# A change to a kernel

A Trainium2 kernel in raw Bass. Each change is traced through the code before it is run; then its result is given, and at the end why.

## The inputs

From the reference program:

~~~python
kernel_name = 'mk_flamingo_gated_d4_seqx_r4_a23e6f'
~~~

The reference program's inputs, by name, type and shape:

~~~text
x: float32 [8, 256, 256]
ctx_1024: float32 [8, 256, 256]
mask_BxS2_bf1: bool [8, 256]
g_xattn: float32 [4]
g_ffn: float32 [4]
L0_ffn_w_gate: float32 [704, 256]
L0_ffn_w_up: float32 [704, 256]
L0_ffn_w_down: float32 [256, 704]
L1_xattn_Wq: float32 [256, 1024]
L1_xattn_Wk: float32 [256, 1024]
L1_xattn_Wv: float32 [256, 1024]
L1_xattn_Wo: float32 [1024, 256]
L1_xattn_bo: float32 [256]
L1_ffn_gate_W: float32 [8, 256]
L1_ffn_w1_e: float32 [8, 256, 1024]
L1_ffn_w3_e: float32 [8, 256, 1024]
L1_ffn_w2_e: float32 [8, 1024, 256]
L1_ffn_w1_s: float32 [8, 256, 128]
L1_ffn_w3_s: float32 [8, 256, 128]
L1_ffn_w2_s: float32 [8, 128, 256]
L2_xattn_W_out: float32 [256, 256]
L2_xattn_b_out: float32 [256]
L2_ffn_w_gate: float32 [768, 256]
L2_ffn_w_up: float32 [768, 256]
L2_ffn_w_down: float32 [256, 768]
L3_ffn_w_gate: float32 [1024, 256]
L3_ffn_w_up: float32 [1024, 256]
L3_ffn_w_down: float32 [256, 1024]
~~~

## The kernel

This version passes the check below. Parts that the changes do not touch are left out, as marked.

~~~python
from contextlib import ExitStack
import concourse.bass as bass
from concourse import mybir
P = 128
F32 = mybir.dt.float32
F32R = mybir.dt.float32r
BF16 = mybir.dt.bfloat16
U32 = mybir.dt.uint32
I32 = mybir.dt.int32
I16 = mybir.dt.int16
U16 = mybir.dt.uint16
U8 = mybir.dt.uint8
# ... lines 13 to 15 left out
B, S, D = 8, 256, 256
TILES = B * S // P
KD = D // P
# ... lines 19 to 33 left out
class Core:
    def __init__(self, nc, ctx):
        self.nc, self.ctx, self.carriers = nc, ctx, 0
    def sb(self, name, shape, dt=F32):
        return self.ctx.enter_context(self.nc.sbuf_tensor(name, shape, dt))
    def sem(self, name):
        return self.ctx.enter_context(self.nc.semaphore(name))
# ... lines 41 to 51 left out
class Stage:
# ... lines 53 to 59 left out
    def sb(self, name, shape, dt=F32):
        return self.ctx.enter_context(self.nc.sbuf_tensor(f"{self.name}_{name}", shape, dt))
    def ps(self, name, shape, dt=F32):
        return self.ctx.enter_context(self.nc.psum_tensor(f"{self.name}_{name}", shape, dt))
# ... lines 64 to 80 left out
def schedule(eng, n, steps):
    most = max(lag for lag, _ in steps)
    def turn(u, par):
        for lag, step in steps:
            if not isinstance(u, int) or 0 <= u - lag < n:
                step(u - lag, (par - lag) % 2)
    first = most + 2 + most % 2
# ... lines 88 to 100 left out
class Norm:
    def __init__(self, core, st, slots=2):
        self.core, self.nc, self.slots = core, core.nc, slots
# ... lines 104 to 118 left out
    def gpsimd_rstd(self, pool, t, par):
        nc = self.nc
        pool.wait_ge(self.var_ready, t + 1)
        nc.gpsimd.tensor_tensor(self.rstd[:, par:par + 1], self.mv[:, par, 1:2], self.core.eps[:, :],
                                ALU.add).then_inc(self.eps_added, 1)
# ... lines 124 to 135 left out
    def gpsimd_rstd_two(self, pool, t):
        nc, s = self.nc, t % self.slots
        pool.wait_ge(self.var_ready, t + 2)
        nc.gpsimd.tensor_tensor(self.rstd[:, s:s + 2], self.mv[:, s:s + 2, 1],
                                self.core.eps[:, :].broadcast_to([P, 2]), ALU.add).then_inc(self.eps_added, 2)
# ... lines 141 to 156 left out
class Banks:
    def __init__(self, st, name, n):
        self.n = n
        self.ps = [st.ps(f"{name}{k}", [P, 512]) for k in range(n)]
        self.filled = [st.sem(f"{name}{k}_filled") for k in range(n)]
        self.empty = [st.sem(f"{name}{k}_empty") for k in range(n)]
class Walk:
    def __init__(self, banks, eng):
        self.banks, self.eng = banks, eng
# ... lines 166 to 172 left out
        for _ in range(uses):
            self.use()
    def fill(self):
        k, n = use = self.use()
        if not isinstance(n, int) or n > 1:
            self.eng.wait_ge(self.banks.empty[k], n - 1)
        return self.banks.ps[k], self.banks.filled[k], use
    def drain(self):
        use = self.use()
        self.when_filled(use)
        return self.banks.ps[use[0]], self.banks.empty[use[0]]
    def when_filled(self, use):
        self.eng.wait_ge(self.banks.filled[use[0]], use[1])
    def when_read(self, use):
        self.eng.wait_ge(self.banks.empty[use[0]], use[1])
    def when_all_read(self):
        for k in range(self.banks.n):
            self.eng.wait_ge(self.banks.empty[k], self.base[k] + self.count[k])
    def loop(self, i, per):
        each = [len(range(k, per, self.banks.n)) for k in range(self.banks.n)]
        before = [b + c for b, c in zip(self.base, self.count)]
# ... lines 194 to 198 left out
class KeysValues:
    PER = 8
    ALL = B * PER
    RING = 4
    def __init__(self, nc, core, ins, ctx):
# ... lines 204 to 208 left out
        st = Stage(nc, ctx, "kv")
# ... lines 210 to 215 left out
        self.stored = [st.sem(f"stored{j}") for j in range(self.RING)]
        self.last = {}
# ... lines 218 to 225 left out
        if bank in self.last:
            pe.wait_ge(self.kept, self.last[bank] + 1)
        self.last[bank] = u
# ... lines 229 to 264 left out
    def all_stored(self, sp):
        for j in range(self.RING):
            sp.wait_ge(self.stored[j], 16 * ((self.ALL - self.PER) // self.RING))
# ... lines 268 to 283 left out
def stage_fast_attention(nc, core, ins):
# ... lines 285 to 287 left out
    with ExitStack() as ctx:
        first = Norm(core, Stage(nc, ctx, "load"), 4)
        st = Stage(nc, ctx, "fa")
# ... lines 291 to 295 left out
        mx, nb = st.sb("mx", [P, 2, KD]), st.sb("nb", [P, 2, KD])
# ... lines 297 to 322 left out
        def _(pe):
# ... lines 324 to 332 left out
            def score(b):
                pe.wait_ge(first.done, 2 * b + 2)
# ... lines 335 to 459 left out
class Fp4:
# ... lines 461 to 463 left out
    def __init__(self, nc, st, name, width, once=False):
        self.nc, self.width, self.nb = nc, width, width // self.BLOCK
        nb = self.nb
# ... lines 467 to 474 left out
        self.step = st.sem(f"{name}_step")
# ... lines 476 to 480 left out
    def find_max(self, dve, n, src):
        self.nc.vector.tensor_reduce(self.amax[:, :], self.blocks(src), AX.X, ALU.max, apply_absolute_value=True
                                     ).then_inc(self.step, 1)
    def find_scale(self, dve, n):
        dve.wait_ge(self.step, n * self.STEPS + 1)
        self.nc.vector.tensor_scalar(self.scale[:, :], self.amax[:, :], -1.0 / 6.0, -1e-12, ALU.mult, ALU.min
                                     ).then_inc(self.step, 1)
    def invert(self, dve, n):
        dve.wait_ge(self.step, n * self.STEPS + 2)
        self.nc.vector.reciprocal(self.rscale[:, :], self.scale[:, :]).then_inc(self.step, 1)
    def shrink(self, dve, n):
        dve.wait_ge(self.step, n * self.STEPS + 3)
        self.nc.vector.tensor_scalar(self.shrunk[:, :], self.rscale[:, :], 2.0 ** -24 - 1.0, None, ALU.mult
                                     ).then_inc(self.step, 1)
    def divide(self, dve, n, src):
        dve.wait_ge(self.step, n * self.STEPS + 4)
        self.nc.vector.tensor_tensor(self.blocks(self.a[:, :]), self.blocks(src), self.wide(self.shrunk[:, :]),
                                     ALU.mult).then_inc(self.step, 1)
    def find_binade(self, dve, n):
        dve.wait_ge(self.step, n * self.STEPS + 5)
        self.nc.vector.tensor_scalar(self.binade[:, :].bitcast(U32), self.a[:, :].bitcast(U32), 0x7F800000, None,
                                     ALU.bitwise_and).then_inc(self.step, 1)
    def find_above(self, act, n, offset):
        act.wait_ge(self.step, n * self.STEPS + 6)
        self.nc.scalar.activation(self.above[:, :], self.binade[:, :], ACT.Relu, bias=offset, scale=self.HALF_MAGIC
                                  ).then_inc(self.step, 1)
    def round_up(self, dve, n):
        dve.wait_ge(self.step, n * self.STEPS + 7)
        self.nc.vector.scalar_tensor_tensor(self.up[:, :], self.above[:, :], self.HALF_MAGIC, self.a[:, :],
                                            ALU.add, ALU.add).then_inc(self.step, 1)
    def round_down(self, dve, n):
        dve.wait_ge(self.step, n * self.STEPS + 8)
        self.nc.vector.scalar_tensor_tensor(self.down[:, :], self.above[:, :], self.HALF_MAGIC, self.up[:, :],
                                            ALU.add, ALU.subtract).then_inc(self.step, 1)
    def multiply(self, dve, n, dst, dst_free=None):
        dve.wait_ge(self.step, n * self.STEPS + 9)
# ... lines 517 to 520 left out
class Fp4Weights:
# ... lines 522 to 524 left out
        st = Stage(nc, ctx, "f4n")
# ... lines 526 to 528 left out
    def load(self, sp):
        rows, full = self.ff // P, self.ff // P * P
# ... lines 531 to 537 left out
def stage_fp4_ffn(nc, core, ins):
# ... lines 539 to 543 left out
    HALF = FF // 2
    with ExitStack() as outer:
# ... lines 546 to 550 left out
        with ExitStack() as ctx:
# ... lines 552 to 556 left out
            ps = st.ps("ps", [P, 2, 4 * P])
            kv_ps = [st.ps(f"kv_ps{j}", [P, 512]) for j in range(2)]
            padded = st.sem("padded")
            filled, copied = st.sem("filled"), st.sem("copied")
# ... lines 561 to 577 left out
            def _(dve):
# ... lines 579 to 611 left out
                dve.wait_ge(quantd.step, 9)
# ... lines 613 to 635 left out
            def _(pe):
# ... lines 637 to 639 left out
                def turn(g0, g1):
                    for g in range(g0, g1):
# ... lines 642 to 647 left out
                        last.then_inc(filled, 1)
# ... lines 649 to 656 left out
            def _(act):
# ... lines 658 to 660 left out
                def copy(g0, g1):
                    for g in range(g0, g1):
                        blocks, out = parts[g]
                        act.wait_ge(filled, g + 1)
# ... lines 665 to 678 left out
        with ExitStack() as ctx:
# ... lines 680 to 818 left out
            def _(dve):
                def product(t, c):
                    dve.wait_ge(silu_done, 2 * t + c + 1)
                    nc.vector.tensor_tensor(h[:, c * HALF:(c + 1) * HALF], sg[:, c, :], ps_u[:, c, 0:HALF], ALU.mult
                                            ).then_inc(h_ready, 1)
# ... lines 824 to 873 left out
def stage_cross_attention(nc, core, ins):
    HEADS, DH = 16, 64
    INNER = HEADS * DH
    PAIRS = HEADS // 2
# ... lines 878 to 881 left out
    with ExitStack() as ctx:
        st = Stage(nc, ctx, "ca")
# ... lines 884 to 891 left out
        kT, v = [kv.kT0, st.sb("kT1", [P, PAIRS, S])], [kv.v0, st.sb("v1", [P, 2, INNER])]
        scored = st.sb("scored", [P, 2, 2, 2, S])
        neg_max, sums, rsums = (st.sb(n, [P, 2, 4]) for n in ("neg_max", "sums", "rsums"))
# ... lines 895 to 947 left out
        def _(pe):
            wm, wt = Walk(main, pe), Walk(turned, pe)
            xT_bank, q_bank, eT_bank = {}, {}, {}
            def fill(b, kind, n):
# ... lines 952 to 970 left out
                else:
# ... lines 972 to 974 left out
                    ps, filled, _ = wm.fill()
# ... lines 976 to 978 left out
                last.then_inc(filled, 1)
            def scores(g):
# ... lines 981 to 985 left out
                for it in range(2):
                    for ps, filled, lo in ((ps0, filled0, 0), (ps1, filled1, DH)):
# ... lines 988 to 990 left out
                        if it == 1:
                            last.then_inc(filled, 1)
            def turn(g):
                pe.wait_ge(norm_done, g + 1)
                for e_ in range(2):
# ... lines 996 to 1000 left out
                    last.then_inc(filled, 1)
# ... lines 1002 to 1063 left out
        def _(dve):
            wm, wt = Walk(main, dve), Walk(turned, dve)
            dve.wait_ge(small_in, 32)
            nc.vector.tensor_scalar(mask_add[:, :, :].rearrange("p b s -> p (b s)"), mask8[:, :], -1.0, -NEG,
                                    ALU.add, ALU.mult).then_inc(mask_ready, 1)
# ... lines 1069 to 1095 left out
            def normalise(g):
                par = g % 2
                dve.wait_ge(exp_done, 4 * (g + 1))
                nc.vector.reciprocal(rsums[:, par, :], sums[:, par, :]).then_inc(recip, 1)
# ... lines 1100 to 1125 left out
        def _(pool):
            pool.wait_ge(bias_ready, 1)
            with pool.Fori(0, TILES) as t:
                nc.gpsimd.tensor_tensor(core.x[:, t, :], core.x[:, t, :], bias[:, :], ALU.add).then_inc(bias_added, 1)
# ... lines 1130 to 1132 left out
        st = Stage(nc, ctx, "nw")
# ... lines 1134 to 1139 left out
def stage_moe(nc, core, ins):
    E = ins["L1_ffn_gate_W"].shape[0]
    F = ins["L1_ffn_w1_e"].shape[2]
    TOP = 2
# ... lines 1144 to 1155 left out
    BUFS = 6
# ... lines 1157 to 1160 left out
    with ExitStack() as ctx:
        st = Stage(nc, ctx, "me")
# ... lines 1163 to 1179 left out
        both = st.sb("both", [P, TILES, E], BF16)
        before = st.sb("before", [P, P], BF16)
        ones = st.sb("ones", [P, P], BF16)
        ranks, sums = st.sb("ranks", [P, TILES, E]), st.sb("tile_sums", [P, TILES, E])
# ... lines 1184 to 1188 left out
        rows = st.sb("rows", [P, BUFS, TOP, D])
# ... lines 1190 to 1194 left out
        pieces = [w13[:, 1, 0, :, :].rearrange("p k f -> p (k f)"), w13[:, 1, 1, :, :].rearrange("p k f -> p (k f)"),
# ... lines 1196 to 1232 left out
        def _(sp):
# ... lines 1234 to 1243 left out
            def segment(e, e_next):
                lo, hi = bound(sp, e), bound(sp, e + 1)
# ... lines 1246 to 1248 left out
                if e_next is not None:
                    sp.wait_ge(y_ps, lo + EARLY)
# ... lines 1251 to 1281 left out
        def _(pe):
# ... lines 1283 to 1335 left out
            def segment(e, buf, arrived):
                lo, hi = bound(pe, e), bound(pe, e + 1)
# ... lines 1338 to 1353 left out
            banks = (ps_g[0], ps_g[1], ps_u[0], ps_u[1])
# ... lines 1355 to 1394 left out
        def _(act):
# ... lines 1396 to 1399 left out
            banks = (ps_g[0], ps_g[1], ps_u[0], ps_u[1])
# ... lines 1401 to 1408 left out
            def silu(c, n, filled, done):
                act.wait_ge(filled, n)
# ... lines 1411 to 1444 left out
        def _(dve):
# ... lines 1446 to 1450 left out
            def add_shared(t, filled, n, done):
                dve.wait_ge(filled, n)
                nc.vector.scalar_tensor_tensor(core.x[:, t, :], ps_y[:, 0:D], shared_gate[:, :], core.x[:, t, :],
                                               ALU.mult, ALU.add).then_inc(done, 1)
# ... lines 1455 to 1469 left out
            def add_rows(t):
# ... lines 1471 to 1476 left out
                nc.vector.scalar_tensor_tensor(core.x[:, t, :], rows[:, t % BUFS, 1, :], gate[:, t, 1:2],
                                               core.x[:, t, :], ALU.mult, ALU.add).then_inc(x_done, 1)
# ... lines 1479 to 1540 left out
            def place_tokens():
# ... lines 1542 to 1552 left out
                first = starts[:, 4, :]
# ... lines 1554 to 1600 left out
        def _(pool):
# ... lines 1602 to 1617 left out
            for t in range(TILES):
# ... lines 1619 to 1621 left out
                for j in range(TOP):
                    nc.gpsimd.indirect_dma_start(
                        out=rows[:, t % BUFS, j, :], out_offset=None, in_=y_list,
# ... lines 1625 to 1628 left out
def stage_local_attention(nc, core, ins):
    HEADS, W = 16, 64
    DH = D // HEADS
    PAIRS = HEADS // 2
    RT = 4
    R = P // RT
    NU = 2
    UNITS = S // W
# ... lines 1637 to 1639 left out
    with ExitStack() as ctx:
        st = Stage(nc, ctx, "la")
# ... lines 1642 to 1644 left out
        ident16 = st.sb("ident16", [P, P], BF16)
        masks = st.sb("masks", [P, 2, 4, P], BF16)
# ... lines 1647 to 1650 left out
        qd = st.sb("qd", [P, 2, KD, NU, 2 * W])
        kT = st.sb("kT", [P, 2, KD, W + S])
# ... lines 1653 to 1656 left out
        rsum = st.sb("rsum", [P, NU * KD * W])
# ... lines 1658 to 1695 left out
        def _(sp):
            wm = Walk(misc, sp)
            ctx_d = ins["ctx_1024"]
            def load(b):
# ... lines 1700 to 1704 left out
                sp.dma_start(vn[W:P, b % 2, 0, :], ctx_d[b, 0:W, :]).then_inc(vn_in[b % 2], 16)
                for nb in range(1, UNITS):
                    sp.dma_start(vn[:, b % 2, nb, :], ctx_d[b, W * (nb - 1):W * (nb + 1), :]).then_inc(vn_in[b % 2], 16)
# ... lines 1708 to 1719 left out
        def _(pe):
            ws, wt, wa, wm = (Walk(banks, pe) for banks in (scores, turned, av, misc))
            pe.wait_ge(const2, 2)
            kept, score_bank, turned_bank = {}, {}, {}
            def weights():
                pe.wait_ge(small_in, 32)
                ps, filled, _ = wm.fill()
# ... lines 1727 to 1730 left out
                last.then_inc(filled, 1)
            def prep(b, part):
                pe.wait_ge(xs_in[b % 2], 32 * (b // 2 + 1))
                ps, filled, kept[b] = wm.fill()
                for kt in range(KD):
                    for h in range(2):
                        last = nc.tensor.transpose(ps[:, kt * S + h * P:kt * S + (h + 1) * P],
                                                   xs[:, b % 2, 2 * part + h, kt * P:(kt + 1) * P],
                                                   core.ident[:, :])
                last.then_inc(filled, 1)
            def score(n, half):
                b, u = divmod(n, NU)
                pe.wait_ge(q_ready, n + 1)
                if u == 0 and half == 0:
                    wm.when_read(kept[b])
                banks = [(r, ws.fill()) for r in SETS[half]]
                for r, (ps, _, use) in banks:
                    score_bank[n, r] = use
                    nc.tensor.matmul(ps[:, :], ident16[:, :], masks[:, int(u > 0), :, :], start=True, stop=False)
                for j in range(4):
                    nb, kt = divmod(j, KD)
                    lo = W * (NU * u + nb)
                    for r, (ps, filled, _) in banks:
                        rows = slice(R * r, R * (r + 1))
                        last = nc.tensor.matmul(ps[:, j * P:(j + 1) * P], qd[rows, n % 2, kt, nb, :],
                                                kT[rows, b % 2, kt, lo:lo + P], start=False, stop=(j == 3))
                        if j == 3:
                            last.then_inc(filled, 1)
            def turn(n, half):
                for r in SETS[half]:
                    ws.when_read(score_bank[n, r])
                    ps, filled, turned_bank[n, r] = wt.fill()
                    for j in range(4):
                        last = nc.tensor.transpose(ps[:, j * P:(j + 1) * P], e[:, n % 2, r, j, :], core.ident[:, :])
                    last.then_inc(filled, 1)
            def weigh(n):
                b, u = divmod(n, NU)
                pe.wait_ge(vz_ready, b + 1)
                for r in range(RT):
                    wt.when_read(turned_bank[n, r])
                ps, filled, _ = wa.fill()
                for j in range(4):
                    nb, kt = divmod(j, KD)
                    for what in range(2):
                        o = (4 * what + j) * W
                        for h in range(2):
                            for r in range(RT):
                                lhs = (ones[:, h, :, :] if what else
                                       vz[:, b % 2, NU * u + nb, RT * kt + r, 2 * h:2 * h + 2, :])
                                last = nc.tensor.matmul(ps[R * r:R * (r + 1), o:o + W],
                                                        lhs.rearrange("p a d -> p (a d)"),
                                                        eT[:, n % 2, r, j, h * W:(h + 1) * W],
                                                        start=(h == 0), stop=(h == 1))
                last.then_inc(filled, 1)
            def final(b):
                if b == B - 1:
                    wa.when_all_read()
                ps, filled, _ = wm.fill()
# ... lines 1789 to 1792 left out
                last.then_inc(filled, 1)
# ... lines 1794 to 1796 left out
        def _(act):
# ... lines 1798 to 1807 left out
            def prep_k(b):
                ps, empty = wm.drain()
                nc.scalar.activation(kT[:, b % 2, :, W:W + S], ps[:, :].rearrange("p (k s) -> p k s", k=KD), ACT.Copy
# ... lines 1811 to 1818 left out
            def turn(n, half):
                if half == 0 and n >= 2:
                    act.wait_ge(av.filled[0], n - 1)
# ... lines 1822 to 1844 left out
        def _(dve):
            ws, wa, wm = (Walk(banks, dve) for banks in (scores, av, misc))
# ... lines 1847 to 1854 left out
            def weigh(n):
                b, u = divmod(n, NU)
                ps, empty = wa.drain()
                half = NU * KD * W
# ... lines 1859 to 1881 left out
        def _(pool):
            nc.gpsimd.memset(kT[:, :, :, 0:W], 0.0).then_inc(const, 1)
            nc.gpsimd.memset(vz[:, :, :, :, :, :], 0.0).then_inc(const, 1)
            nc.gpsimd.memset(vn[0:W, :, 0, :], 0.0).then_inc(const, 1)
            nc.gpsimd.memset(own[:, :], 1.0).then_inc(const, 1)
            nc.gpsimd.memset(ones[:, :, :, :], 0.0).then_inc(const, 1)
            nc.gpsimd.memset(masks[:, :, :, :], 0.0).then_inc(const, 1)
# ... lines 1889 to 1891 left out
            for r in range(RT):
                part = own[R * r:R * (r + 1), :]
# ... lines 1894 to 1904 left out
            nc.gpsimd.memset(masks[:, 0, 0:KD, 0:W], NEG).then_inc(const2, 1)
            nc.gpsimd.tensor_copy(ident16[:, :], core.ident[:, :]).then_inc(const2, 1)
# ... lines 1907 to 1909 left out
            def spread(n):
                b, u = divmod(n, NU)
                if n >= 2:
                    pool.wait_ge(scores.filled[RT - 1], n - 1)
# ... lines 1914 to 1923 left out
            def prep_x(b):
# ... lines 1925 to 1927 left out
                if b >= 2:
                    pool.wait_ge(av.filled[0], NU * (b - 1))
# ... lines 1930 to 1978 left out
def int_gate_up(nc, core, ins, wT, scal, gate, up, tern):
    FF = gate.shape[2]
    HALF = FF // 2
    with ExitStack() as ctx:
        st = Stage(nc, ctx, "ig")
# ... lines 1984 to 1990 left out
        part, total, inv = (st.sb(n, [P, 3]) for n in ("part", "total", "inv"))
        minus_magic = st.sb("minus_magic", [P, 1])
        w_in = [st.sem(f"w_in{w}") for w in range(3)]
        summed, reduced, clipped, made = (st.sem(n) for n in ("summed", "reduced", "clipped", "made"))
        bits = Chain(st.sem("bits"), 8)
        ps_x = st.ps("ps_x", [P, 512])
        ps = [st.ps(f"ps{j}", [P, 512]) for j in range(4)]
# ... lines 1998 to 2056 left out
        def _(dve):
# ... lines 2058 to 2077 left out
            def bit_sum(w):
                dve.wait_ge(w_in[w], 16)
                nc.vector.tensor_reduce(part[:, w:w + 1], nat[:, w, :], AX.X, ALU.add, apply_absolute_value=True
                                        ).then_inc(summed, 1)
# ... lines 2082 to 2113 left out
        def _(pool):
            pool.wait_ge(summed, 3)
# ... lines 2116 to 2119 left out
def int_gating(nc, core, scal, magic, gate, up, tern):
# ... lines 2121 to 2125 left out
    RING = 4
    for phase in range(2):
        with ExitStack() as ctx:
# ... lines 2129 to 2134 left out
            product, maxed, reached = (st.sem(n) for n in ("product", "maxed", "reached"))
            ends = Chain(st.sem("ends"), 12)
            ident16, ident_ready = st.sb("ident16", [P, P], BF16), st.sem("ident_ready")
            next_ps = [st.ps(f"next{j}", [P, 512]) for j in range(2)]
            filled, copied = st.sem("filled"), st.sem("copied")
# ... lines 2140 to 2149 left out
            def _(act):
                nc.scalar.preload_act_table(ACT.Sigmoid)
                def integers(t):
                    if t >= RING:
                        act.wait_ge(product, t - RING + 1)
                    nc.scalar.activation(gi[:, t % RING, :], gate[:, t, :], ACT.Copy, scale=r_gate).then_inc(gi_ready, 1)
# ... lines 2156 to 2161 left out
                def up_integers(t):
                    if t >= RING:
                        act.wait_ge(product, t - RING + 1)
                    nc.scalar.activation(ui[:, t % RING, :], up[:, t, :], ACT.Copy, scale=scal[:, 7:8]
                                         ).then_inc(ui_ready, 1)
                def copy_next(g):
                    out = parts[g][1]
                    act.wait_ge(filled, g + 1)
# ... lines 2170 to 2183 left out
            def _(pe):
                pe.wait_ge(ident_ready, 1)
                for g, (blocks, _) in enumerate(parts):
# ... lines 2187 to 2191 left out
                    last.then_inc(filled, 1)
            @block.vector
            def _(dve):
                def maximum(t):
                    dve.wait_ge(product, t + 1)
                    nc.vector.tensor_reduce(tile_max[:, t:t + 1], gate[:, t, :], AX.X, ALU.max,
                                            apply_absolute_value=True).then_inc(maxed, 1)
                def sigmoid_integers(t):
                    dve.wait_ge(sig_ready, t + 1)
                    if t >= 2:
                        dve.wait_ge(product, t - 1)
# ... lines 2203 to 2206 left out
                for t in range(TILES):
# ... lines 2208 to 2218 left out
                    nc.vector.tensor_tensor(gate[:, t, :], gi[:, t % RING, :], other, ALU.mult).then_inc(product, 1)
# ... lines 2220 to 2237 left out
            def _(pool):
                nc.gpsimd.tensor_copy(ident16[:, :], core.ident[:, :]).then_inc(ident_ready, 1)
# ... lines 2240 to 2246 left out
        st = Stage(nc, ctx, "id")
# ... lines 2248 to 2309 left out
def stage_scan(nc, core, ins):
    TB, TG = 16, 4
    NBLK, NG = S // TB, S // TG
    LR = 1.0 / D
    ROW = TG * S + TG
    PAIRS = NBLK * (NBLK + 1) // 2
    gd = nc.dram_tensor("scan_g", [B, NG * ROW], F32, kind="Internal").ap()
    band = nc.dram_tensor("scan_g_band", [NG, B, TG, 2 * TG], F32, kind="Internal").ap()
    with ExitStack() as outer:
        y_all = Stage(nc, outer, "sc").sb("y_all", [P, KD, B, S])
        with ExitStack() as ctx:
            keep = Stage(nc, ctx, "sk")
            p0 = keep.sb("p0", [P, KD, B, S])
            gm = keep.sb("gm", [P, PAIRS, B, TB])
            scan_products(nc, core, ins, gd, band, p0, gm, LR, TG)
            scan_steps(nc, core, gd, band, p0, gm, y_all, LR, TB, TG)
        stage_tail(nc, core, ins, y_all)
def gram_pair(n, k):
    return n * (n + 1) // 2 + k
def load_gram(sp, gd, gm, b, n):
    TB = 16
    rows = gd[b, 0:S * S].rearrange("(k s t) -> s k t", s=TB, t=S)
    return sp.dma_start(gm[b:P:B, gram_pair(n, 0):gram_pair(n, n) + 1, b, :], rows[:, 0:n + 1, TB * n:TB * (n + 1)])
def scan_products(nc, core, ins, gd, band, p0, gm, LR, TG):
    NG = S // TG
    with ExitStack() as ctx:
        st = Stage(nc, ctx, "sp")
# ... lines 2337 to 2346 left out
        def _(sp):
            load_batches(sp, core, ins, xs, xs_in, lambda e, n: e.wait_ge(turned, n),
                         cs, cs_in, lambda e, n: e.wait_ge(turned, n))
            for b in range(B):
                sp.wait_ge(g_out[b % 2], 16 * (b // 2 + 1))
                rows = gd[b, :].rearrange("(n r) -> n r", n=NG)[:, 0:TG * S].rearrange("n (i t) -> n i t", t=S)
                sp.dma_start(band[0:NG - 1, b, :, :], rows[0:NG - 1, :, 0:2 * TG]).then_inc(band_out, 16)
                sp.dma_start(band[NG - 1, b, :, 0:TG], rows[NG - 1, :, 0:TG]).then_inc(band_out, 16)
# ... lines 2355 to 2412 left out
        def _(dve):
# ... lines 2414 to 2418 left out
            def back(b, par):
                dve.wait_ge(products, b + 1)
                nc.vector.tensor_scalar(p0[:, :, bass.ds(b, 1), :].rearrange("p h o t -> p (h o) t"),
                                        ps_p[:, par, :, :], 1.0, None, ALU.mult).then_inc(p0_ready, 1)
            pipeline(dve, B, front, back)
def scan_steps(nc, core, gd, band, p0, gm, y_all, LR, TB, TG):
    NBLK, NG = S // TB, S // TG
    PER = TB // TG
    C = KD * B
    SENT = NG - 2
    PASSES = 28
    QUARTER = (0, 1, 0, 1, 2, 3, 0, 1, 0, 1, 2, 3, 0, 1, 2, 3)
    with ExitStack() as ctx:
        st = Stage(nc, ctx, "ss")
        gb = st.sb("gb", [P, 2, PER, B, TG, 2 * TG])
        v = st.sb("v", [P, C, S])
        nq = st.sb("nq", [P, 2, C])
        adds = st.sb("adds", [P, 2, C, 2 * TG])
        left = st.sb("left", [P, 2, C, 2 * TG])
        far = st.sb("far", [P, C, TG])
        az = st.sb("az", [P, 2, C, 1 + TG])
        ra = st.sb("ra", [P, C])
        z = st.sb("z", [P, 2, KD, TG, B])
        zT = st.sb("zT", [P, NBLK, KD, P])
        ps_z = [st.ps(f"ps_z{j}", [P, 512]) for j in range(2)]
        acc = [st.ps(f"acc{j}", [P, KD, 512]) for j in range(2)]
        idle = st.ps("idle", [P, 512])
        gb_in = [st.sem(f"gb_in{j}") for j in range(2)]
        gm_in = [st.sem(f"gm_in{n}") for n in range(NBLK)]
        v_ready, y_ready, yz_ready, z_ready = (st.sem(n) for n in ("v_ready", "y_ready", "yz_ready", "z_ready"))
        z_ps, zT_ready, acc_ready, merged = (st.sem(n) for n in ("z_ps", "zT_ready", "acc_ready", "merged"))
        own = st.sem("own")
        block = ctx.enter_context(nc.Block())
        def by_batch(ap):
            return ap.rearrange("p (h b) -> p h b", b=B) if len(ap.shape) == 2 else ap.rearrange(
                "p (h b) t -> p h b t", b=B)
        @block.sync
        def _(sp):
            def load_band(k):
                groups = band.rearrange("n b i c -> n (b i c)")
                full = PER if k < NBLK - 1 else PER - 1
                sp.dma_start(gb[:, k % 2, 0:full, :, :, :].rearrange("p g b i c -> p (g b i c)"),
                             groups[PER * k:PER * k + full, :].rearrange("n r -> (n r)").partition_broadcast(P)
                             ).then_inc(gb_in[k % 2], 16)
                if full < PER:
                    sp.dma_start(gb[:, k % 2, full, :, :, 0:TG],
                                 band[NG - 1, :, :, 0:TG].partition_broadcast(P)).then_inc(gb_in[k % 2], 16)
            load_band(0)
            load_band(1)
            for k in range(2, NBLK):
                for b in range(B):
                    load_gram(sp, gd, gm, b, k).then_inc(gm_in[k], 16)
                sp.wait_ge(v_ready, TB * (k - 1) + 1)
                load_band(k)
        @block.scalar
        def _(act):
            nc.scalar.preload_act_table(ACT.Sigmoid)
            for t in range(S):
                m, i = divmod(t, TG)
                act.wait_ge(v_ready, t + 1)
                nc.scalar.activation(y_all[:, :, :, t], by_batch(v[:, :, t]), ACT.Sigmoid).then_inc(y_ready, 1)
                if m < SENT:
                    if i == 0 and m >= 2:
                        act.wait_ge(z_ready, m - 1)
                    nc.scalar.activation(az[:, m % 2, :, 1 + i], v[:, :, t], ACT.Sigmoid).then_inc(yz_ready, 1)
                if i == 1 and 0 < m <= SENT:
                    k, g = divmod(m - 1, PER)
                    rows = slice(32 * g, 32 * (g + 1))
                    act.wait_ge(z_ps, m)
                    nc.scalar.activation(zT[rows, k, :, :].rearrange("p h n -> p (h n)"),
                                         ps_z[(m - 1) % 2][rows, 0:KD * P], ACT.Copy).then_inc(zT_ready, 1)
        @block.vector
        def _(dve):
            count = [0]
            def step(ins):
                ins.then_inc(own, 1)
                count[0] += 1
                return count[0]
            def product(out, t, c0, c1):
                m, i = divmod(t, TG)
                k, g = divmod(m, PER)
                return nc.vector.tensor_tensor(
                    by_batch(out), gb[:, k % 2, g, :, i, c0:c1].unsqueeze(1).broadcast_to([P, KD, B, c1 - c0]),
                    y_all[:, :, :, t:t + 1].broadcast_to([P, KD, B, c1 - c0]), ALU.mult)
            def decayed(out, t, src, n):
                return nc.vector.scalar_tensor_tensor(
                    out, nq[:, t % 2, :].unsqueeze(2).broadcast_to([P, C, n]), 1.0, src, ALU.add, ALU.mult)
            nq_done, summed = {}, [0]
            def square(t):
                yt = y_all[:, :, :, t]
                dve.wait_ge(y_ready, t + 1)
                nq_done[t] = step(nc.vector.scalar_tensor_tensor(by_batch(nq[:, t % 2, :]), yt, -LR, yt,
                                                                 ALU.mult, ALU.mult))
            def token(t):
                m, i = divmod(t, TG)
                behind = TG - 1 - i
                reach = behind if m == NG - 1 else behind + TG
                old = behind if i == 0 else reach
                first = old if i == TG - 1 else 1
                add, lft = adds[:, t % 2, :, :], left[:, t % 2, :, :]
                step(product(add[:, :, 0:old], t, i + 1, i + 1 + old))
                dve.wait_ge(own, max(nq_done[t], summed[0]))
                left_done = step(decayed(lft[:, :, 0:first], t, v[:, :, t + 1:t + 1 + first], first))
                if m < NG - 1:
                    if i == 0:
                        a_done = step(decayed(az[:, m % 2, :, 0:1], t, az[:, 1 - m % 2, :, 0:1], 1))
                    else:
                        n = 1 + i if m < SENT else 1
                        if n > 1:
                            dve.wait_ge(yz_ready, t)
                        a_done = step(decayed(az[:, m % 2, :, 0:n], t, az[:, m % 2, :, 0:n], n))
                dve.wait_ge(own, left_done)
                nc.vector.tensor_tensor(v[:, :, t + 1:t + 1 + first], add[:, :, 0:first], lft[:, :, 0:first], ALU.add
                                        ).then_inc(v_ready, 1)
                cols = slice(t + 1 + first, t + 1 + old)
                if i == 2 and m < NG - 1:
                    c0 = (m + 1) % PER * TG
                    if m == 0:
                        past = p0[:, :, :, TG:2 * TG]
                    else:
                        past = acc[(m + 1) // PER % 2][:, :, 0:P].rearrange("p h (b t) -> p h b t", b=B)[
                            :, :, :, c0:c0 + TG]
                    left_done = step(decayed(lft[:, :, first:old], t, v[:, :, cols], old - first))
                    if m > 0:
                        dve.wait_ge(acc_ready, m)
                    dve.wait_ge(own, a_done)
                    nc.vector.tensor_tensor(by_batch(far[:, :, :]), past,
                                            by_batch(az[:, m % 2, :, 0:1]).broadcast_to([P, KD, B, TG]), ALU.mult
                                            ).then_inc(merged, 1)
                    dve.wait_ge(own, left_done)
                    left_done = step(nc.vector.tensor_tensor(lft[:, :, first:old], lft[:, :, first:old],
                                                             add[:, :, first:old], ALU.add))
                    square(t + 1)
                    dve.wait_ge(merged, m + 1)
                    dve.wait_ge(own, left_done)
                    summed[0] = step(nc.vector.tensor_tensor(v[:, :, cols], lft[:, :, first:old], far[:, :, :], ALU.add))
                    return
                if old > first:
                    left_done = step(decayed(lft[:, :, first:old], t, v[:, :, cols], old - first))
                if i == 0 and m < NG - 1:
                    step(product(v[:, :, TG * (m + 1):TG * (m + 2)], t, TG, 2 * TG))
                if i == TG - 1 and m < SENT:
                    dve.wait_ge(own, a_done)
                    ra_done = step(nc.vector.reciprocal(ra[:, :], az[:, m % 2, :, 0]))
                    dve.wait_ge(own, ra_done)
                    dve.wait_ge(yz_ready, t + 1)
                    if m >= 2:
                        dve.wait_ge(z_ps, m - 1)
                    nc.vector.tensor_tensor(z[:, m % 2, :, :, :].rearrange("p h i b -> p h b i"),
                                            by_batch(az[:, m % 2, :, 1:1 + TG]),
                                            by_batch(ra[:, :].unsqueeze(2)).broadcast_to([P, KD, B, TG]), ALU.mult
                                            ).then_inc(z_ready, 1)
                if old > first:
                    dve.wait_ge(own, left_done)
                    step(nc.vector.tensor_tensor(v[:, :, cols], add[:, :, first:old], lft[:, :, first:old], ALU.add))
                if t + 1 < S - 1:
                    square(t + 1)
            step(nc.vector.memset(az[:, 1, :, 0:1], 1.0))
            nc.vector.tensor_copy(by_batch(v[:, :, 0:TG]), p0[:, :, :, 0:TG]).then_inc(v_ready, 1)
            square(0)
            for t in range(S - 1):
                if t % TB == 0:
                    k = t // TB
                    dve.wait_ge(gb_in[k % 2], 16 * (k // 2 + 1) + (16 if k == NBLK - 1 else 0))
                token(t)
        @block.tensor
        def _(pe):
            def start_block(n):
                for h in range(KD):
                    nc.tensor.matmul(acc[n % 2][:, h, 0:P], core.ident[:, :], p0[:, h, :, TB * n:TB * (n + 1)],
                                     start=True, stop=True, skip_group_check=True)
            def whole(n, k):
                for h in range(KD):
                    nc.tensor.matmul(acc[n % 2][:, h, 0:P], zT[:, k, h, :],
                                     gm[:, gram_pair(n, k), :, :].rearrange("p b t -> p (b t)"),
                                     start=False, stop=True, skip_group_check=True)
            def group(n, m, c0):
                k, g = divmod(m, PER)
                rows = slice(32 * g, 32 * (g + 1))
                for h in range(KD):
                    last = nc.tensor.matmul(
                        acc[n % 2][:, h, 0:P].rearrange("p (b t) -> p b t", b=B)[:, :, c0:TB],
                        zT[rows, k, h, :], gm[rows, gram_pair(n, k), :, c0:TB],
# ... lines 2602 to 2608 left out
            for m in range(SENT):
                k, g = divmod(m, PER)
                rows = slice(32 * g, 32 * (g + 1))
# ... lines 2612 to 2617 left out
                for h in range(KD):
                    last = nc.tensor.matmul(ps_z[m % 2][rows, h * P:(h + 1) * P],
# ... lines 2620 to 2632 left out
                if g < 2:
                    group(k, m, TG * (g + 2)).then_inc(acc_ready, 1)
# ... lines 2635 to 2642 left out
def stage_tail(nc, core, ins, y_all):
    FF = ins["L3_ffn_w_gate"].shape[0]
    FT = FF // P
    HALF = FF // 2
# ... lines 2647 to 2650 left out
    with ExitStack() as ctx:
        st = Stage(nc, ctx, "bt")
# ... lines 2653 to 2683 left out
        def at(step, t):
            if 0 <= t < TILES:
                step(t)
# ... lines 2687 to 2694 left out
        def _(pe):
            def turn_y(t):
# ... lines 2697 to 2701 left out
                for h in range(KD):
                    last = nc.tensor.transpose(ps_yo[:, h * P:(h + 1) * P],
                                               y_all[:, h, b, half * P:(half + 1) * P], core.ident[:, :])
# ... lines 2705 to 2713 left out
            def product(t, w, banks, sem, read):
                pe.wait_ge(xT_ready, t + 1)
                for c in range(2):
                    if t >= 1:
                        pe.wait_ge(read, 2 * t + c - 1)
                    for kt in range(KD):
                        last = nc.tensor.matmul(banks[c][:, :], xT[:, t % 2, kt, :],
                                                wT[:, w, kt, c * HALF:(c + 1) * HALF],
                                                start=(kt == 0), stop=(kt == KD - 1))
                    last.then_inc(sem, 1)
# ... lines 2724 to 2755 left out
        def _(act):
# ... lines 2757 to 2779 left out
            def scale_h(t):
# ... lines 2781 to 2783 left out
                for c in range(2):
                    cols = slice(c * HALF, (c + 1) * HALF)
# ... lines 2786 to 2802 left out
        def _(dve):
# ... lines 2804 to 2825 left out
            def product(t):
                for c in range(2):
                    cols = slice(c * HALF, (c + 1) * HALF)
                    dve.wait_ge(sg_ready, 2 * t + c + 1)
                    dve.wait_ge(up_ps, 2 * t + c + 1)
                    if t >= 2:
                        dve.wait_ge(ha_ready, 2 * (t - 2) + c + 1)
                    nc.vector.tensor_tensor(hp[:, t % 2, cols], sg[:, t % 2, cols], ps_u[c][:, :], ALU.mult
                                            ).then_inc(hp_ready, 1)
# ... lines 2835 to 2898 left out
        core = Core(nc, ctx)
        core.out = out
        core.x = core.sb("x_res", [P, TILES, D])
        core.xn = core.sb("x_norm", [P, TILES, D])
        core.ident = core.sb("ident", [P, P])
        core.minus_half = core.sb("minus_half", [P, 1])
        core.eps = core.sb("eps", [P, 1])
        core.carrier = core.sb("carrier", [P, CARRIERS])
        core.tg = core.sb("tanh_g", [P, 8])
# ... lines 2908 to 2939 left out
~~~

## The check

Each version is built for the chip and then run in the instruction-level simulator with its race detector on. The run must end, and the outputs must be finite and agree with the reference within bounds. A version can fail by a data race, a semaphore race, a deadlock, NaN or inf, wrong values, a read of memory that it has not written, or a refusal by the build. The simulator fills memory that was never written with NaN and refuses most reads of bytes that still belong to an earlier tile. The race detector takes semaphore waits and drains, with what follows from them, as order. Queue order serves between TensorE's matmuls and transposes, except in the row-tile case below; on another engine it does not order a compute instruction's write after an earlier compute instruction's read, whatever the distance. It also counts as data races, when nothing orders them, two engines on one PSUM bank and 32-partition quadrant, reads included; two matmuls from different row tiles of one tiling mode into one bank and quadrant; and two Pool instructions in which different Q7 cores both read or both write the same 16 partitions, the cores being counted from each operand's start partition. A wait on an engine's compute instruction covers its earlier compute instructions. Most reads of SBUF or PSUM bytes last written under another tensor's name are refused, padding included.

## Change 1, to the kernel above

~~~diff
--- before.py
+++ after.py
@@ -2431,7 +2431,6 @@
     with ExitStack() as ctx:
         st = Stage(nc, ctx, "ss")
         gb = st.sb("gb", [P, 2, PER, B, TG, 2 * TG])
-        v = st.sb("v", [P, C, S])
         nq = st.sb("nq", [P, 2, C])
         adds = st.sb("adds", [P, 2, C, 2 * TG])
         left = st.sb("left", [P, 2, C, 2 * TG])
@@ -2443,6 +2442,8 @@
         ps_z = [st.ps(f"ps_z{j}", [P, 512]) for j in range(2)]
         acc = [st.ps(f"acc{j}", [P, KD, 512]) for j in range(2)]
         idle = st.ps("idle", [P, 512])
+        RING = 32
+        sums = st.ps("sums", [P, C, RING])
         gb_in = [st.sem(f"gb_in{j}") for j in range(2)]
         gm_in = [st.sem(f"gm_in{n}") for n in range(NBLK)]
         v_ready, y_ready, yz_ready, z_ready = (st.sem(n) for n in ("v_ready", "y_ready", "yz_ready", "z_ready"))
@@ -2452,6 +2453,12 @@
         def by_batch(ap):
             return ap.rearrange("p (h b) -> p h b", b=B) if len(ap.shape) == 2 else ap.rearrange(
                 "p (h b) t -> p h b t", b=B)
+        def v(t0, t1):
+            assert t0 // RING == (t1 - 1) // RING
+            return sums[:, :, t0 % RING:t0 % RING + t1 - t0]
+        def pieces(t0, t1):
+            cut = -(-(t0 + 1) // RING) * RING
+            return [(t0, t1)] if t1 <= cut else [(t0, cut), (cut, t1)]
         @block.sync
         def _(sp):
             def load_band(k):
@@ -2476,11 +2483,11 @@
             for t in range(S):
                 m, i = divmod(t, TG)
                 act.wait_ge(v_ready, t + 1)
-                nc.scalar.activation(y_all[:, :, :, t], by_batch(v[:, :, t]), ACT.Sigmoid).then_inc(y_ready, 1)
+                nc.scalar.activation(y_all[:, :, :, t:t + 1], by_batch(v(t, t + 1)), ACT.Sigmoid).then_inc(y_ready, 1)
                 if m < SENT:
                     if i == 0 and m >= 2:
                         act.wait_ge(z_ready, m - 1)
-                    nc.scalar.activation(az[:, m % 2, :, 1 + i], v[:, :, t], ACT.Sigmoid).then_inc(yz_ready, 1)
+                    nc.scalar.activation(az[:, m % 2, :, 1 + i:2 + i], v(t, t + 1), ACT.Sigmoid).then_inc(yz_ready, 1)
                 if i == 1 and 0 < m <= SENT:
                     k, g = divmod(m - 1, PER)
                     rows = slice(32 * g, 32 * (g + 1))
@@ -2518,7 +2525,7 @@
                 add, lft = adds[:, t % 2, :, :], left[:, t % 2, :, :]
                 step(product(add[:, :, 0:old], t, i + 1, i + 1 + old))
                 dve.wait_ge(own, max(nq_done[t], summed[0]))
-                left_done = step(decayed(lft[:, :, 0:first], t, v[:, :, t + 1:t + 1 + first], first))
+                left_done = step(decayed(lft[:, :, 0:first], t, v(t + 1, t + 1 + first), first))
                 if m < NG - 1:
                     if i == 0:
                         a_done = step(decayed(az[:, m % 2, :, 0:1], t, az[:, 1 - m % 2, :, 0:1], 1))
@@ -2528,9 +2535,9 @@
                             dve.wait_ge(yz_ready, t)
                         a_done = step(decayed(az[:, m % 2, :, 0:n], t, az[:, m % 2, :, 0:n], n))
                 dve.wait_ge(own, left_done)
-                nc.vector.tensor_tensor(v[:, :, t + 1:t + 1 + first], add[:, :, 0:first], lft[:, :, 0:first], ALU.add
+                nc.vector.tensor_tensor(v(t + 1, t + 1 + first), add[:, :, 0:first], lft[:, :, 0:first], ALU.add
                                         ).then_inc(v_ready, 1)
-                cols = slice(t + 1 + first, t + 1 + old)
+                rest = t + 1 + first, t + 1 + old
                 if i == 2 and m < NG - 1:
                     c0 = (m + 1) % PER * TG
                     if m == 0:
@@ -2538,7 +2545,7 @@
                     else:
                         past = acc[(m + 1) // PER % 2][:, :, 0:P].rearrange("p h (b t) -> p h b t", b=B)[
                             :, :, :, c0:c0 + TG]
-                    left_done = step(decayed(lft[:, :, first:old], t, v[:, :, cols], old - first))
+                    left_done = step(decayed(lft[:, :, first:old], t, v(*rest), old - first))
                     if m > 0:
                         dve.wait_ge(acc_ready, m)
                     dve.wait_ge(own, a_done)
@@ -2551,12 +2558,13 @@
                     square(t + 1)
                     dve.wait_ge(merged, m + 1)
                     dve.wait_ge(own, left_done)
-                    summed[0] = step(nc.vector.tensor_tensor(v[:, :, cols], lft[:, :, first:old], far[:, :, :], ALU.add))
+                    summed[0] = step(nc.vector.tensor_tensor(v(*rest), lft[:, :, first:old], far[:, :, :], ALU.add))
                     return
                 if old > first:
-                    left_done = step(decayed(lft[:, :, first:old], t, v[:, :, cols], old - first))
+                    for c0, c1 in pieces(*rest):
+                        left_done = step(decayed(lft[:, :, c0 - t - 1:c1 - t - 1], t, v(c0, c1), c1 - c0))
                 if i == 0 and m < NG - 1:
-                    step(product(v[:, :, TG * (m + 1):TG * (m + 2)], t, TG, 2 * TG))
+                    step(product(v(TG * (m + 1), TG * (m + 2)), t, TG, 2 * TG))
                 if i == TG - 1 and m < SENT:
                     dve.wait_ge(own, a_done)
                     ra_done = step(nc.vector.reciprocal(ra[:, :], az[:, m % 2, :, 0]))
@@ -2570,11 +2578,13 @@
                                             ).then_inc(z_ready, 1)
                 if old > first:
                     dve.wait_ge(own, left_done)
-                    step(nc.vector.tensor_tensor(v[:, :, cols], add[:, :, first:old], lft[:, :, first:old], ALU.add))
+                    for c0, c1 in pieces(*rest):
+                        part = slice(c0 - t - 1, c1 - t - 1)
+                        step(nc.vector.tensor_tensor(v(c0, c1), add[:, :, part], lft[:, :, part], ALU.add))
                 if t + 1 < S - 1:
                     square(t + 1)
             step(nc.vector.memset(az[:, 1, :, 0:1], 1.0))
-            nc.vector.tensor_copy(by_batch(v[:, :, 0:TG]), p0[:, :, :, 0:TG]).then_inc(v_ready, 1)
+            nc.vector.tensor_copy(by_batch(v(0, TG)), p0[:, :, :, 0:TG]).then_inc(v_ready, 1)
             square(0)
             for t in range(S - 1):
                 if t % TB == 0:
~~~

### Trace

1. Hunks in order.
 - `v = st.sb("v", [P, C, S])` goes.
 - `RING = 32` and the PSUM tensor `sums = st.ps("sums", [P, C, RING])` arrive.
 - Helpers `v(t0, t1)` (a slice at `t % RING`, with an assert) and `pieces` (a split at a ring edge) arrive.
 - Scalar: the two Sigmoid activations read `v(t, t + 1)` from `sums`.
 - Vector: the `decayed` source, the `v_ready` write, the `i == 2` branch, the rest-of-window reads and writes, the `i == 0` product and the first copy all use `sums`.
 - `cols` becomes `rest`. No semaphore, wait or increment is added for the bank.

2. PSUM space. `C = KD * B = 16`, and 16 * 32 * 4 = 2048 bytes, one bank. `ps_z` takes 2, each `acc` is `[P, 2, 512]` and so 2 banks (4 in total), `idle` 1, `sums` 1. The sum is 8 of 8 banks. `scan_products` has closed its own stack, and the printed outer `Stage` calls `sc` and `sk` hold only SBUF. The omitted part of the Core set-up is not visible, but every printed Core tensor is SBUF. The space fits exactly on the printed lines.

3. Do the slices ever trip `assert t0 // RING == (t1 - 1) // RING`?
 - `i = 0`, t = 4m: `first = 1`, old = 3, so rest = [4m+2, 4m+4), inside a group. The product covers [4m+4, 4m+8), aligned to 4.
 - `i = 1`: old = 6, rest = [4m+3, 4m+8). At t = 29 this is [31, 36), and `pieces` gives cut = ceil(32/32) * 32 = 32, hence (31, 32), (32, 36).
 - `i = 2`: old = 5, rest = [4m+4, 4m+8), aligned, so the unsplit `v(*rest)` holds.
 - `i = 3`: first = old = 4, v(4m+4, 4m+8), aligned.
 - Last group, m = 63: t = 254 has i = 2, old = 1, first = 1, so `old > first` is false and no empty slice is formed.
 The assert never fires.

4. Slot reuse. The window alive at one moment is at most from t to 4m+8, under 12 columns of 32. Token 24 (m = 6, i = 0) writes 28..31 and token 28 writes 32..35, which are columns 0..3. The old tokens 0..3 were read by the ScalarE long before, since `square(t)` waits `y_ready` and the z step waits `yz_ready, t + 1`. No live value is overwritten. First writers also check out: the copy writes 0..3, and the product at `i == 0` writes each later group before `decayed` reads it at `i = 1`.

5. Operand legality. In `decayed` the inputs are `nq` (SBUF) and a `v` slice (PSUM). In the sums the inputs are `add`, `lft` and `far`, all SBUF, with a PSUM output. The `past` instruction reads `acc` and `az`. No VectorE instruction takes two PSUM tensors, and every write is fp32, so the rules in the Trainium skill's PSUM page on one PSUM input and on 4-byte writes are met. The shape `[P, C, 1]` goes through the 3-D arm of `by_batch` to match `y_all[:, :, :, t:t + 1]`. Nothing here stops the build.

6. Does anything keep ScalarE and VectorE apart on the single bank of `sums`? Both work on all 128 partitions, so all four quadrants are shared. The Trainium skill's PSUM page states that two engines on one bank and quadrant collide, ScalarE read against VectorE read included, even at disjoint columns. Each pair therefore needs a semaphore order.

7. First trip. VectorE copies into columns 0..3 and sets `v_ready` to 1. ScalarE at t = 0 waits `v_ready, 1`, reads column 0 for `y_all` (`y_ready` 1), then issues a second read, `nc.scalar.activation(az[:, m % 2, :, 1 + i:2 + i], v(t, t + 1), ...)`, which signals only `yz_ready`. VectorE meanwhile passes `dve.wait_ge(y_ready, t + 1)` in `square(0)`, then the `add` product, then `dve.wait_ge(own, max(nq_done[t], summed[0]))`. It next issues `decayed(lft[:, :, 0:first], t, v(t + 1, t + 1 + first), first)`, reading column 1. Could an earlier wait cover the `az` read? `y_ready` 1 covers only the earlier activation, `own` is VectorE's own counter, and token 0 waits `yz_ready` nowhere. The two reads of the bank are unordered.

8. The rest of token 0. After `wait_ge(own, left_done)` VectorE writes column 1, which is also unordered with that `az` read, and `v_ready` becomes 2. ScalarE may then read column 1 for token 1. VectorE goes straight on: `old > first` (3 > 1), so `decayed` reads columns 2..3, the `i == 0` product writes columns 4..7, and a sum writes columns 2..3. The first later wait on ScalarE is `y_ready, 2` inside `square(1)`, after all three. These pairs are also unordered. With `v` in SBUF they touched disjoint bytes and had no bank to share.

9. Middle trip, t = 29 (m = 7, i = 1). `dve.wait_ge(yz_ready, t)` demands 29, covering reads through token 28. It comes after `decayed(... v(t + 1, ...))`, so that read still races with token 28's `az` read. After `v_ready` reaches 31, the two `pieces` reads and two writes run beside ScalarE's read of column 30. The `i == 2` branch likewise reads `v(*rest)` directly after the `v_ready` increment.

10. Last trip, t = 254: `az` is not updated by ScalarE for m >= 62, and rest is empty. The final read by ScalarE follows `v_ready` 256 with no later VectorE access to `sums`, so this trip is clean. It does not undo the earlier ones.

11. Other outcomes. The waits and increments keep their counts apart from `own`, which follows `count[0]` through each `step`, so the split pieces stay consistent and no deadlock appears. Values would be right on disjoint bytes. The certain fault is the missing order between ScalarE's reads and VectorE's reads and writes of the one `sums` bank, present from token 0 on. The forecast is a data race reported as a PSUM bank conflict, with a build refusal only a remote alternative through unseen PSUM use.

Verdict before the run: it fails with a data race (chance of passing: 3 in 100).

### Result

The version failed with a data race.

~~~text
PsumBankConflict: PSUM bank conflict (core 0): DVE READ(ss_sums) and the earlier Activation READ(ss_sums) both use PSUM bank 7, partitions 0-31, and nothing orders them: the earlier instruction is Activation instruction #1361 and engine DVE is only synchronized with Activation instructions through #1360.
Prior Instruction I-15161 : ACT Activation out=[dt.float32@ss_az_set+1:[[160, 128], [5, 16]]] in=[dt.float32@ss_sums_set:[[512, 128], [32, 16]], 0, 1, 0] func=ActivationFunctionType.Sigmoid  update:S[ss_yz_ready]++1
Current Instruction I-16112 : DVE TensorScalarPtr wait:S[ss_own]>=2 out=[dt.float32@ss_left_set:[[256, 128], [8, 16]]] in=[dt.float32@ss_nq_set:[[32, 128], [1, 16]], 1, dt.float32@ss_sums_set+1:[[512, 128], [32, 16]]] op0=AluOpType.add reverse0=False op1=AluOpType.mult reverse1=False apply_transpose=False is_tensor_scalar_addr=False is_scalar_tensor_tensor=True is_tensor_tensor_scan=False negate_second_output=False  update:S[ss_own]++1
~~~

## Trying a fix

Step 7 found it. Activation #1361 is token 0's `az` read of `ss_sums`, signalling `ss_yz_ready`; DVE I-16112 is token 0's first `decayed`, synchronized only through #1360, the `y_all` read. Steps 8 and 9 give the sibling pairs, so every token needs ScalarE's last read awaited.

~~~diff
--- before.py
+++ after.py
@@ -2538,4 +2538,8 @@
                 nc.vector.tensor_tensor(v(t + 1, t + 1 + first), add[:, :, 0:first], lft[:, :, 0:first], ALU.add
                                         ).then_inc(v_ready, 1)
+                if t + 1 < TG * SENT:
+                    dve.wait_ge(yz_ready, t + 2)
+                else:
+                    dve.wait_ge(y_ready, t + 2)
                 rest = t + 1 + first, t + 1 + old
                 if i == 2 and m < NG - 1:
@@ -2586,4 +2590,5 @@
             step(nc.vector.memset(az[:, 1, :, 0:1], 1.0))
             nc.vector.tensor_copy(by_batch(v(0, TG)), p0[:, :, :, 0:TG]).then_inc(v_ready, 1)
+            dve.wait_ge(yz_ready, 1)
             square(0)
             for t in range(S - 1):
~~~

Each `v_ready` increment now hands the bank to ScalarE, and VectorE touches `sums` again only after its last read: `yz_ready` for tokens below 248, `y_ready` up to 256. The counts match the increments. ScalarE's reads need only `z_ready` m - 1, and its copy at i == 1 already stood before VectorE's next `y_ready` wait, so no cycle is expected. The left-out TensorE waits, and a second fault hidden by the first, are the remaining risk. Chance of passing: 88 in 100.

The patched version passed the check.

The pass confirms that the two kinds of wait order ScalarE's reads of the `sums` bank against VectorE's accesses; no chip ran the patched version. It is a cure that keeps the PSUM ring and gives up the overlap of those reads with VectorE's sums. "every token" is too wide: token 254's wait guards nothing, as no VectorE access to `sums` follows. One pair in step 9 was already ordered by `y_ready` 30.

## Why change 1 failed

The rule comes from the check and the Trainium skill's PSUM page: two engines on one PSUM bank and quadrant need an order, reads against reads included. In SBUF two reads did not conflict, and VectorE wrote other columns than the one that ScalarE was reading.

A chip could be harmed: the PSUM page measures this pairing of reads as `PSUM_COLLISION` with mostly wrong read data when the accesses overlap. This kernel on a chip: not run.

The trace in hindsight. The forecast was right, and step 7 decided it.

Step 9 is false where it says "that read still races with token 28's `az` read". `square(29)`, issued at the end of token 28, waits `y_ready` 30, and ScalarE issues that `y_all` activation after token 28's `az` read, so that read is covered. The open partner is token 29's own `az` read, the same pattern as at t = 0.

The result settles the space question of step 2, which rested partly on unseen set-up lines: the build accepted the tensor. The message does not name the later pairs of step 8. The patched version orders them too, but no run tested either of its two hunks alone.

To carry over. When a buffer that two engines share moves from SBUF to PSUM, check every pair of their accesses by bank and quadrant, reads against reads too, and find which increment each wait really covers when one engine issues two reads under different semaphores.
